# A change to a kernel

A Trainium2 kernel in raw Bass. Each change is traced through the code before it is run; then its result is given, and at the end why.

## The inputs

The reference program's inputs, by name, type and shape:

~~~text
x: float32 [32, 128, 256]
ctx_1024: float32 [32, 128, 256]
g_xattn: float32 [1]
g_ffn: float32 [1]
L0_xattn_wq_w: float32 [256, 256]
L0_xattn_wq_b: float32 [256]
L0_xattn_wk_w: float32 [256, 256]
L0_xattn_wk_b: float32 [256]
L0_xattn_wv_w: float32 [256, 256]
L0_xattn_wv_b: float32 [256]
L0_xattn_dense_w: float32 [256, 256]
L0_xattn_dense_b: float32 [256]
L0_ffn_router_w: float32 [256, 14]
L0_ffn_w1: float32 [14, 256, 512]
L0_ffn_b1: float32 [14, 512]
L0_ffn_w2: float32 [14, 512, 256]
L0_ffn_b2: float32 [14, 256]
~~~

## The kernel

This version passes the check below. Parts that the changes do not touch are left out, as marked.

~~~python
from contextlib import ExitStack
import numpy as np
import concourse.bass as bass
from concourse import mybir
P = 128
B = 32
D = 256
DC = D // P
H = 16
DH = D // H
HQ = 4
QUADS = H // HQ
RT = 32
HT = RT // DH
VB = 32
HG = H // DC
E = 14
F = 512
FC = F // P
TOK = B * P
REGION = TOK + P
SLOTS = (TOK - E) // P + E
R = 5
IDLE_ROWS = (SLOTS - TOK // P) * P
ROW = 2 * D
NEG = -1.0e9
EPS = 1e-5
NO_TOKEN = TOK
NAMES = E * REGION + IDLE_ROWS
LOGIT = D
RANK = LOGIT + 16
HEAD_OF = [ch * HG + HT * q + v for q in range(QUADS) for ch in range(DC) for v in range(HT)]
B1_AT = DC * F
B2_AT = B1_AT + FC
UPW = B2_AT + D
# ... lines 36 to 39 left out
ALU = mybir.AluOpType
ACT = mybir.ActivationFunctionType
AX_X = mybir.AxisListType.X
CONST_COLS = {}
# ... lines 44 to 66 left out
    def __init__(self, i, k):
        self.i, self.k = i, k
        self.n = i * 4 + k
        self.slot = k % 4
        self.par = k % 2
        self.round = i + k // 4
        self.static = isinstance(i, int)
    def ok(self, last=B - 1):
        return not self.static or 0 <= self.n <= last
    def back(self, k):
        return Batch(self.i, self.k - k)
def wait(eng, sem, value):
    if isinstance(value, int) and value <= 0:
        return
    eng.wait_ge(sem, value)
def run_steps(eng, step, deepest=9):
    first = -(-deepest // 4)
    for t in range(4 * first):
        step(Batch(0, t))
    with eng.Fori(first, B // 4) as i:
        for j in range(4):
            step(Batch(i, j))
    for t in range(B, B + deepest):
        step(Batch(B // 4, t - B))
def flamingo_kernel(nc, x, ctxt, gates, wq, wk, wv, wd, bqk, bv, bd, rw, w1b, w2, consts, out):
    token_rows = nc.dram_tensor("token_rows", [TOK + P, ROW], F32, kind="Internal").ap()
    token_names = nc.dram_tensor("token_names", [NAMES, 2], I32, kind="Internal").ap()
    x_view = x.rearrange("b s d -> s b d")
    out_rows = out.rearrange("b s d -> (b s) d")
    with ExitStack() as ctx:
        def sb(name, shape, dt=F32):
            return ctx.enter_context(nc.sbuf_tensor(name, shape, dt))
        def sem(name):
            return ctx.enter_context(nc.semaphore(name))
        w_ring = sb("w_ring", [P, R, UPW])
        W2 = sb("W2", [P, E, FC, D])
        C = sb("C", [P, consts.shape[1]])
        def const(name):
            a, b = CONST_COLS[name]
            return C[:, a:b]
        ident = const("ident")
        later_bf = sb("later_bf", [P, HQ, RT], BF16)
        rows_of_bf = sb("rows_of_bf", [P, P // RT, P], BF16)
        before_bf = sb("before_bf", [P, P], BF16)
        ones_bf = sb("ones_bf", [P, P], BF16)
        rows = sb("rows", [P, 4, ROW])
        gate_raw = sb("gate_raw", [P, 2])
        gate = sb("gate", [P, 2])
        half = sb("half", [P, 1])
        logits = sb("logits", [P, 4, E])
        onehot = sb("onehot", [P, 2, E], BF16)
        pair_seen = sb("pair_seen", [P, E], BF16)
        seen = sb("seen", [P, E], BF16)
# ... lines 120 to 134 left out
        stats2 = sb("stats2", [P, 4, 6])
        moments2 = sb("moments2", [P, 4, 2])
        rstd2 = sb("rstd2", [P, 4, 2])
# ... lines 138 to 140 left out
        ARENA = 16000
        arena = sb("arena", [P, ARENA])
        taken = [0]
        def part(n):
            taken[0] += n
            assert taken[0] <= ARENA, taken
            return arena[:, taken[0] - n:taken[0]]
        wq_sb = part(DC * D).rearrange("p (c n) -> p c n", c=DC)
        wk_sb = part(DC * D).rearrange("p (c n) -> p c n", c=DC)
        wv_sb = part(DC * D).rearrange("p (c n) -> p c n", c=DC)
        wd_sb = part(DC * D).rearrange("p (c n) -> p c n", c=DC)
        rw_sb = part(DC * E).rearrange("p (c n) -> p c n", c=DC)
        bqk_sb = part(2 * DC)
        bv_sb = part(DC)
        resid_bias = part(D)
# ... lines 156 to 161 left out
        k_t = part(D).rearrange("p (c s) -> p c s", c=DC)
        k_masked = part(2 * DC * HT * P).rearrange("p (r c v s) -> p r c v s", r=2, c=DC, v=HT)
# ... lines 164 to 169 left out
        bd_rep = attn_t
        bv_rep = x_biased[:, 3, :].rearrange("p (c s) -> p c s", c=DC)
# ... lines 172 to 192 left out
        bank = [ctx.enter_context(nc.psum_tensor(f"bank{k}", [P, 512], F32)) for k in range(8)]
        hid_bank = [bank[k] for k in (0, 1, 2, 6, 7)]
        small_loaded = sem("small_loaded")
        consts_loaded = sem("consts_loaded")
        attn_w_loaded = sem("attn_w_loaded")
        experts_loaded = sem("experts_loaded")
        x_loaded = [sem(f"x_loaded{r}") for r in range(4)]
        c_loaded = [sem(f"c_loaded{r}") for r in range(4)]
        idle_written = sem("idle_written")
        setup_pool = sem("setup_pool")
        tanh_done = sem("tanh_done")
        consts_cast = sem("consts_cast")
        bv_spread = sem("bv_spread")
        out_bias_done = sem("out_bias_done")
        resid_bias_ready = sem("resid_bias_ready")
# ... lines 208 to 215 left out
        k_masked_ready = sem("k_masked_ready")
# ... lines 217 to 219 left out
        rstd2_ready = sem("rstd2_ready")
        scores_ready = sem("scores_ready")
# ... lines 222 to 224 left out
        k_ready = sem("k_ready")
# ... lines 226 to 231 left out
        wd_scaled = sem("wd_scaled")
# ... lines 233 to 240 left out
        stats2_done = sem("stats2_done")
        moments2_ready = sem("moments2_ready")
        rstd2_step = sem("rstd2_step")
        h_ready = sem("h_ready")
# ... lines 245 to 249 left out
        seen_ready = sem("seen_ready")
# ... lines 251 to 255 left out
        pool_waits = sem("pool_waits")
        vector_waits = sem("vector_waits")
        counts_done = sem("counts_done")
        table_step = sem("table_step")
# ... lines 260 to 266 left out
        base_ready = sem("base_ready")
# ... lines 268 to 272 left out
        block = ctx.enter_context(nc.Block())
        @block.sync
        def _(sp):
            sp.dma_start(C[:, :], consts).then_inc(consts_loaded, 16)
            def hold(sem_, value):
                wait(sp, sem_, value)
                if not isinstance(value, int):
                    sp.sem_inc(load_waits, 1)
            def load(b):
                hold(x_used, b.n - 3)
                hold(xn_ready, b.n - 3)
                sp.dma_start(x_in[:, b.slot, :], x_view[:, bass.ds(b.n, 1), :]
                             .rearrange("s b d -> s (b d)")).then_inc(x_loaded[b.slot], 16)
                hold(v_done, b.n - 3)
                sp.dma_start(c_in[:, b.slot, :, :].rearrange("p c s -> p (c s)"),
                             ctxt[:, bass.ds(b.n, 1), :].rearrange("p b n -> p (b n)")
                             ).then_inc(c_loaded[b.slot], 16)
            def store(b):
                hold(h_ready, b.n + 1)
                sp.dma_start(token_rows[bass.ds(b.n * P, P), :], rows[:, b.slot, :]).then_inc(row_stored[b.slot], 16)
            def step(t):
                if t.ok():
                    load(t)
                b = t.back(6)
                if b.ok():
                    store(b)
                if t.static and t.n == 0:
                    for dst, src in ((wq_sb, wq), (wk_sb, wk), (wv_sb, wv), (wd_sb, wd), (rw_sb, rw)):
                        sp.dma_start(dst, src).then_inc(attn_w_loaded, 16)
            run_steps(sp, step)
            for r in range(4):
                hold(name_stored[r], 16 * (B // 4) + 16)
            hold(tables_ready, 1)
            def load_names(r, s):
                row = sp.value_load(slot_rows[0:1, bass.ds(s, 1)], min_val=0, max_val=NAMES - P)
                sp.dma_start(slot_names[:, bass.ds(s, 1), :].rearrange("p s o -> p (s o)"), token_names[bass.ds(row, P), :]
                             ).then_inc(names_loaded[r], 16)
            def load_up(r, s):
                ex = sp.value_load(slot_expert[0:1, bass.ds(s, 1)], min_val=0, max_val=E - 1)
                sp.dma_start(w_ring[:, r, :], w1b[bass.ds(ex, 1), :, :].rearrange("e p n -> (e p) n")
                             ).then_inc(up_loaded[r], 16)
            for k in range(R):
                load_names(k, k)
                load_up(k, k)
            with sp.Fori(1, SLOTS // R) as i:
                for k in range(R):
                    hold(names_loaded[k], i * 16)
                    load_names(k, i * R + k)
                    hold(hid_t_ready, i * R + (k - R + 1))
                    hold(base_ready, i * R + (k - R + 1))
                    load_up(k, i * R + k)
        @block.gpsimd
        def _(pool):
            done = [0]
            def link(ins):
                done[0] += 1
                ins.then_inc(setup_pool, 1)
                pool.wait_ge(setup_pool, done[0])
            pool.memset(half[:, :], -0.5)
            pool.memset(values, 0.0)
            pool.memset(seen[:, :], 0.0)
            pool.memset(ones_bf[:, :], 1.0)
            link(pool.memset(rows[:, 3, :], 0.0))
            pool.dma_start(token_rows[TOK:TOK + P, :], rows[:, 3, :]).then_inc(idle_written, 16)
            no_names = k_masked.rearrange("p r c v s -> p (r c v s)").bitcast(I32)[:, 0:NAMES // P * 2]
            link(pool.memset(no_names, NO_TOKEN))
            blank = token_names.rearrange("(p n) o -> p (n o)", p=P)
            for r in range(4):
                n = slice(r * NAMES // P // 2, (r + 1) * NAMES // P // 2)
                pool.dma_start(blank[:, n], no_names[:, n]).then_inc(name_stored[r], 16)
            pool.wait_ge(idle_written, 16)
            for r in range(4):
                pool.wait_ge(name_stored[r], 16)
            pool.wait_ge(consts_loaded, 16)
            pool.wait_ge(resid_bias_ready, 1)
            def hold(sem_, value):
                wait(pool, sem_, value)
                if not isinstance(value, int):
                    pool.sem_inc(pool_waits, 1)
            def inverse_std(b, var, rs, counter, done_):
                pool.tensor_scalar(rs[:, b.slot, 0:1], var, EPS, None, ALU.add).then_inc(counter, 1)
                hold(counter, b.n + 1)
                pool.tensor_tensor(rs[:, b.slot, 1:2], rs[:, b.slot, 0:1], half[:, :], ALU.pow).then_inc(done_, 1)
            def step(t):
                a1, a2, c, h, g = t.back(1), t.back(2), t.back(4), t.back(5), t.back(9)
                if c.ok():
                    hold(rinv_ready, c.n + 1)
                    hold(mixed_done, t.n - 4)
                    for gr in range(DC):
                        ins = pool.tensor_copy(
                            rinv_rep[:, gr * P:(gr + 1) * P].rearrange("p (j e w) -> p j e w", j=HQ, e=HT),
                            rinv[:, gr * HG:(gr + 1) * HG].rearrange("p (e j o) -> p j e o", j=HQ, o=1)
                            .to_broadcast([P, HQ, HT, DH]))
                    ins.then_inc(rinv_rep_ready, 1)
                if h.ok():
                    hold(moments2_ready, h.n + 1)
                    inverse_std(h, moments2[:, h.slot, 1:2], rstd2, rstd2_step, rstd2_ready)
                if a1.ok():
                    hold(moments_ready, a1.n + 1)
                    inverse_std(a1, moments[:, a1.slot, 1:2], rstd, rstd_step, rstd_ready)
                if a2.ok():
                    hold(x_loaded[a2.slot], (a2.round + 1) * 16)
                    hold(x2_ready, a2.n - 3)
                    pool.tensor_tensor(x_biased[:, a2.slot, :], x_in[:, a2.slot, :], resid_bias,
                                       ALU.add).then_inc(x_used, 1)
                    hold(k_ready, a2.n + 1)
                    hold(scores_ready, a2.n - 1)
                    for ch in range(DC):
                        ins = pool.tensor_tensor(
                            k_masked[:, a2.par, ch, :, :],
                            k_t[:, ch, :].rearrange("p (o s) -> p o s", o=1).to_broadcast([P, HT, P]),
                            const("headmask").rearrange("p (v o) -> p v o", o=1).to_broadcast([P, HT, P]),
                            ALU.mult)
                    ins.then_inc(k_masked_ready, 1)
                if g.ok() and g.par == 1:
                    for b in (g.back(1), g):
                        hold(name_stored[b.slot], b.round * 16 + 16)
                        pool.tensor_copy(name[:, b.slot, 0:1],
                                         const("token")[:, bass.ds(b.n, 1)]).then_inc(token_written, 1)
                    hold(token_written, g.n + 1)
                    hold(pos_ready, g.n + 1)
                    hold(weight_ready, g.n + 1)
                    for b in (g.back(1), g):
                        pool.indirect_dma_start(
                            out=token_names, out_offset=bass.IndirectOffsetOnAxis(ap=pos[:, b.slot:b.slot + 1], axis=0),
                            in_=name[:, b.slot, :], in_offset=None).then_inc(name_stored[b.slot], 16)
            run_steps(pool, step)
            for r in range(4):
                hold(row_stored[r], 16 * (B // 4))
            hold(tables_ready, 1)
            def fetch(r, s, rnd):
                hold(names_loaded[r], rnd * 16 + 16)
                pool.tensor_copy(fetch_idx[:, r:r + 1], slot_names[:, bass.ds(s, 1), 0]).then_inc(fetch_named, 1)
                hold(fetch_named, s + 1)
                pool.indirect_dma_start(
                    out=g_rows[:, r, :], out_offset=None, in_=token_rows,
                    in_offset=bass.IndirectOffsetOnAxis(ap=fetch_idx[:, r:r + 1], axis=0)
                ).then_inc(rows_fetched[r], 16)
            def store(r, s):
                hold(idx_ready, s + 1)
                hold(out_ready, s + 1)
                pool.indirect_dma_start(
                    out=out_rows, out_offset=bass.IndirectOffsetOnAxis(ap=g_name[:, r, 0:1], axis=0),
                    in_=g_out[:, r, :], in_offset=None, bounds_check=TOK - 1, oob_is_err=False
                ).then_inc(out_stored[r], 16)
            for k in range(R):
                fetch(k, k, 0)
            with pool.Fori(0, SLOTS // R - 1) as i:
                for k in range(R):
                    store(k, i * R + k)
                    fetch(k, i * R + (k + R), i + 1)
            for k in range(R):
                store(k, SLOTS - R + k)
            for k in range(R):
                pool.wait_ge(out_stored[k], 16 * (SLOTS // R))
        @block.scalar
        def _(act):
            act.dma_start(gate_raw[:, :], gates.to_broadcast([P, 2])).then_inc(small_loaded, 16)
            act.dma_start(bqk_sb, bqk).then_inc(small_loaded, 16)
            act.dma_start(bv_sb, bv).then_inc(small_loaded, 16)
            act.dma_start(bd_rep, bd.to_broadcast([P, D])).then_inc(small_loaded, 16)
            act.wait_ge(small_loaded, 64)
            act.activation(gate[:, :], gate_raw[:, :], ACT.Tanh).then_inc(tanh_done, 1)
            for e in range(E):
                act.dma_start(W2[:, e, :, :].rearrange("p c n -> p (c n)"), w2[e]).then_inc(experts_loaded, 16)
            def step(t):
                a, b, d, e = t.back(2), t.back(3), t.back(6), t.back(7)
                def exponentials(q):
                    act.wait_ge(max_ready, b.n * 4 + (q + 1))
                    wait(act, probs_transposed, b.n * 4 + (q - 3))
                    for v in range(HQ):
                        h = q * HQ + v
                        ins = act.activation(probs[:, q, v, :], bank[q][:, v * P:(v + 1) * P], ACT.Exp,
                                             bias=negmax[:, b.par, h:h + 1], accum_out=rsum[:, b.par, h:h + 1])
                    ins.then_inc(probs_ready, 1)
                def transposed_probs(q):
                    act.wait_ge(probs_transposed, b.n * 4 + (q + 1))
                    wait(act, av_done, b.n)
                    act.activation(probs_t[:, q, :, :].rearrange("p v s -> p (v s)"),
                                   bank[4 + q % 2][:, :], ACT.Copy).then_inc(probs_t_scalar, 1)
                if a.ok() or d.ok():
                    lo, hi = (0 if a.ok() else DC), (4 if d.ok() else DC)
                    act.wait_ge(xh_transposed, t.n - 1)
                    wait(act, mixed_done, t.n - 4)
                    if a.ok():
                        wait(act, qk_done, a.n - 1)
                    act.activation(xh_t[:, t.par, lo:hi, :].rearrange("p c s -> p (c s)"),
                                   bank[6][:, lo * P:hi * P], ACT.Copy).then_inc(xh_ready, 1)
                if b.ok():
                    for q in range(3):
                        exponentials(q)
                if a.ok():
                    act.wait_ge(q_ready, a.n + 1)
                    wait(act, k_masked_ready, a.n)
                    for ch in range(DC):
                        ins = act.activation(k_t[:, ch, :], bank[6][:, (DC + ch) * P:(DC + ch + 1) * P],
                                             ACT.Identity, bias=bqk_sb[:, DC + ch:DC + ch + 1])
                    ins.then_inc(k_ready, 1)
                if b.ok():
                    exponentials(3)
                if a.ok():
                    act.wait_ge(v_done, a.n + 1)
                    wait(act, av_done, a.n - 3)
                    for e_ in range(HT):
                        ins = act.activation(values[:, a.slot, e_, :, e_ * DH:(e_ + 1) * DH],
                                             bank[0][:, e_ * P:(e_ + 1) * P].rearrange("p (h w) -> p h w", h=HG),
                                             ACT.Copy)
                    ins.then_inc(v_raw_ready, 1)
                if e.ok() and e.par == 1:
                    act.wait_ge(shifted_ready, e.n + 1)
                    act.activation(exp_logits[:, :, :], shifted[:, :, :], ACT.Exp).then_inc(exp_logits_ready, 2)
                if b.ok():
                    transposed_probs(2)
                    transposed_probs(3)
            run_steps(act, step)
            def gelu(k, s, rnd):
                act.wait_ge(up_loaded[k], rnd * 16 + 16)
                act.wait_ge(hid_done, s + 1)
                for ch in range(FC):
                    ins = act.activation(hid_t[:, k, ch, :], hid_bank[k][:, ch * P:(ch + 1) * P], ACT.Gelu,
                                         bias=w_ring[:, k, B1_AT + ch:B1_AT + ch + 1])
                ins.then_inc(hid_t_ready, 1)
            with act.Fori(0, SLOTS // R) as i:
                for k in range(R):
                    gelu(k, i * R + k, i)
        @block.vector
        def _(dve):
            dve.wait_ge(consts_loaded, 16)
            dve.tensor_copy(rows_of_bf[:, :, :].rearrange("p g q -> p (g q)"), const("rows_of"))
            dve.tensor_copy(later_bf[:, :, :], const("later").rearrange("p (o k) -> p o k", o=1)
                            .to_broadcast([P, HQ, RT]))
            dve.tensor_copy(before_bf[:, :], const("before")).then_inc(consts_cast, 1)
            dve.wait_ge(small_loaded, 64)
            dve.tensor_copy(bv_rep, bv_sb.rearrange("p (c o) -> p c o", o=1).to_broadcast([P, DC, P])
                            ).then_inc(bv_spread, 1)
            dve.wait_ge(out_bias_done, 1)
            dve.tensor_tensor(resid_bias, bank[7][:, 0:D], bd_rep, ALU.add).then_inc(bv_spread, 1)
            dve.wait_ge(bv_spread, 2)
            dve.wait_ge(tanh_done, 1)
            dve.tensor_scalar(resid_bias, resid_bias, gate[:, 0:1], None, ALU.mult).then_inc(resid_bias_ready, 1)
            dve.tensor_scalar(wd_sb, wd_sb, gate[:, 0:1], None, ALU.mult).then_inc(wd_scaled, 1)
            def step(t):
                a, a1, a2, b, c, h, e, f = t, t.back(1), t.back(2), t.back(3), t.back(4), t.back(5), t.back(7), t.back(8)
                def maxima(q):
                    dve.wait_ge(scores_ready, b.n + 1)
                    dve.tensor_reduce(negmax[:, b.par, q * HQ:(q + 1) * HQ],
                                      bank[q][:, :].rearrange("p (v k) -> p v k", v=HQ),
                                      axis=AX_X, op=ALU.max, negate=True).then_inc(max_ready, 1)
                def transposed_probs(q):
                    dve.wait_ge(probs_transposed, b.n * 4 + (q + 1))
                    wait(dve, av_done, b.n)
                    dve.tensor_copy(probs_t[:, q, :, :].rearrange("p v s -> p (v s)"),
                                    bank[4 + q % 2][:, :]).then_inc(probs_t_vector, 1)
                def normed(n, dst, src, mom, rs, ready, signal):
                    dve.wait_ge(ready, n.n + 1)
                    dve.tensor_scalar(dst, src, mom[:, n.slot, 0:1], rs[:, n.slot, 1:2],
                                      ALU.subtract, ALU.mult).then_inc(signal, 1)
                if b.ok():
                    maxima(0)
# ... lines 532 to 534 left out
                if b.ok():
                    for q in range(1, QUADS):
                        maxima(q)
                mixed = c.ok() or e.ok() or (f.ok() and f.par == 1)
                if mixed:
                    dve.wait_ge(mixed_done, t.n - 3)
                if c.ok():
                    ins = dve.tensor_copy(rinv_t, bank[5][:, 0:D])
                    ins.then_inc(rinv_t_ready, 1)
                if a.ok():
                    dve.wait_ge(stats_done, a.n + 1)
                    dve.sem_inc(vector_waits, 1)
                    dve.bn_aggr(moments[:, a.slot, :], stats[:, a.slot, :]).then_inc(moments_ready, 1)
                if c.ok():
                    dve.wait_ge(rinv_t_ready, c.n + 1)
                    dve.wait_ge(av_done, c.n + 1)
                    wait(dve, dense_done, c.n)
                    dve.tensor_tensor(attn_t, bank[7][:, 0:D], rinv_t, ALU.mult).then_inc(attn_ready, 1)
                if mixed:
                    if e.ok():
# ... lines 555 to 565 left out
                if a2.ok():
                    dve.wait_ge(qk_done, a2.n + 1)
                    wait(dve, scores_ready, a2.n - 1)
                    for ch in range(DC):
# ... lines 570 to 572 left out
                if e.ok() and e.par == 1:
# ... lines 574 to 582 left out
                    dve.tensor_tensor(route_order[:, :, :], route_eq[:, :, :],
                                      const("first").rearrange("p (o e) -> p o e", o=1).to_broadcast([P, 2, E]),
                                      ALU.mult).then_inc(route_step, 1)
                    dve.wait_ge(route_step, base + 3)
                    dve.tensor_reduce(route_pick[:, :], route_order[:, :, :], axis=AX_X,
# ... lines 588 to 592 left out
                if c.ok():
# ... lines 594 to 596 left out
                    dve.tensor_tensor(rows[:, c.slot, D:2 * D], bank[7][:, D:2 * D], x_biased[:, c.slot, :],
                                      ALU.add).then_inc(x2_ready, 1)
                if b.ok():
                    transposed_probs(0)
                    transposed_probs(1)
                if a1.ok():
                    wait(dve, xh_transposed, a1.n - 1)
                    normed(a1, xn[:, a1.par, :], x_in[:, a1.slot, :], moments, rstd, rstd_ready, xn_ready)
                if c.ok():
                    dve.wait_ge(x2_ready, c.n + 1)
                    dve.bn_stats(stats2[:, c.slot, :], rows[:, c.slot, D:2 * D]).then_inc(stats2_done, 1)
                if b.ok():
                    dve.wait_ge(probs_ready, b.n * 4 + 4)
                    wait(dve, rinv_rep_ready, b.n)
                    dve.reciprocal(rinv[:, :], rsum[:, b.par, :]).then_inc(rinv_ready, 1)
                if h.ok():
                    normed(h, rows[:, h.slot, 0:D], rows[:, h.slot, D:2 * D], moments2, rstd2, rstd2_ready, h_ready)
                if f.ok() and f.par == 1:
                    base = (f.n - 1) * 4
                    dve.wait_ge(exp_logits_ready, f.n + 1)
                    dve.tensor_reduce(exp_sum[:, :], exp_logits[:, :, :], axis=AX_X,
                                      op=ALU.add).then_inc(route_step, 1)
                    dve.tensor_tensor(pair_seen[:, :], onehot[:, 0, :], onehot[:, 1, :],
                                      ALU.add).then_inc(route_step, 1)
                    dve.wait_ge(mixed_ready, t.n - 3)
                    dve.tensor_tensor(rank_at[:, :, :], rank_at[:, :, :], onehot[:, :, :],
                                      ALU.mult).then_inc(route_step, 1)
                    dve.wait_ge(route_step, base + 5)
                    dve.reciprocal(exp_inv[:, :], exp_sum[:, :]).then_inc(route_step, 1)
                    dve.wait_ge(route_step, base + 6)
                    dve.tensor_tensor(seen[:, :], seen[:, :], pair_seen[:, :], ALU.add).then_inc(seen_ready, 2)
                    dve.wait_ge(route_step, base + 7)
                    dve.tensor_reduce(pos_f[:, :], rank_at[:, :, :], axis=AX_X,
                                      op=ALU.add).then_inc(pos_summed, 2)
                    dve.wait_ge(route_step, base + 8)
                    for n in (f.back(1), f):
                        wait(dve, name_stored[n.slot], n.round * 16 + 16)
                    dve.tensor_scalar(name[:, f.slot - 1:f.slot + 1, 1].bitcast(F32),
                                      exp_inv[:, :], gate[:, 1:2], None, ALU.mult).then_inc(weight_ready, 2)
                    dve.wait_ge(pos_summed, f.n + 1)
                    dve.tensor_copy(pos[:, f.slot - 1:f.slot + 1], pos_f[:, :]).then_inc(pos_ready, 2)
                if c.ok():
                    dve.wait_ge(stats2_done, c.n + 1)
                    dve.sem_inc(vector_waits, 1)
                    dve.bn_aggr(moments2[:, c.slot, :], stats2[:, c.slot, :]).then_inc(moments2_ready, 1)
            run_steps(dve, step)
            done = [0]
            def link(ins):
                done[0] += 1
                ins.then_inc(table_step, 1)
                dve.wait_ge(table_step, done[0])
            def over_e(ap, n):
                return ap.rearrange("p (s o) -> p s o", o=1).to_broadcast([P, n, E])
            def over_s(ap):
                return ap.rearrange("p (o e) -> p o e", o=1).to_broadcast([P, SLOTS, E])
            dve.wait_ge(counts_done, 1)
            dve.memset(t_one, 1.0)
            link(dve.tensor_copy(t_cnt, bank[7][:, 0:E]))
# ... lines 655 to 659 left out
            link(dve.tensor_tensor(t_a, over_s(t_cum), over_e(const("slot"), SLOTS), ALU.is_le))
# ... lines 661 to 663 left out
            link(dve.tensor_tensor(t_c, const("slot"), t_c, ALU.subtract))
# ... lines 665 to 670 left out
            def up(r, s):
                dve.wait_ge(gx_transposed, s + 1)
                dve.tensor_copy(g_xt[:, r, :, :].rearrange("p c s -> p (c s)"), bank[3][:, 0:D]).then_inc(gx_ready, 1)
            def base(r, s, rnd):
                wait(dve, out_stored[r], rnd * 16)
                dve.tensor_copy(g_name[:, r, :], slot_names[:, bass.ds(s, 1), :].rearrange("p s o -> p (s o)")
                                ).then_inc(idx_ready, 1)
                dve.wait_ge(up_loaded[r], rnd * 16 + 16)
                dve.wait_ge(idx_ready, s + 1)
                dve.scalar_tensor_tensor(g_base[:, r, :], w_ring[:, r, B2_AT:B2_AT + D], g_name[:, r, 1:2].bitcast(F32),
                                         g_rows[:, r, D:2 * D], ALU.mult, ALU.add).then_inc(base_ready, 1)
            def result(r, s):
                dve.wait_ge(base_ready, s + 1)
                dve.wait_ge(y_done, s + 1)
                dve.scalar_tensor_tensor(g_out[:, r, :], bank[5][:, 0:D], g_name[:, r, 1:2].bitcast(F32),
                                         g_base[:, r, :], ALU.mult, ALU.add).then_inc(out_ready, 1)
            def slot(k, s, rnd, ahead=True):
                base(k, s, rnd)
                if ahead:
                    up((k + 2) % R, s + 2)
                result(k, s)
# ... lines 692 to 699 left out
                slot(k, SLOTS - R + k, SLOTS // R - 1, ahead=k + 2 < R)
        @block.tensor
        def _(pe):
            pe.wait_ge(attn_w_loaded, 16 * 5)
            pe.wait_ge(bv_spread, 1)
            for ch in range(DC):
                ins = pe.matmul(bank[7][:, 0:D], bv_rep[:, ch, :], wd_sb[:, ch, :], start=(ch == 0), stop=(ch == DC - 1))
            ins.then_inc(out_bias_done, 1)
            pe.wait_ge(resid_bias_ready, 1)
            pe.wait_ge(consts_cast, 1)
            pe.wait_ge(wd_scaled, 1)
            def step(t):
                a, b, c, d, e, f = (t.back(k) for k in (2, 3, 4, 6, 7, 8))
                def scores():
                    for g in range(P // RT):
                        for q in range(QUADS):
                            rt = slice(RT * q, RT * q + RT)
                            pe.matmul(bank[q][:, :].rearrange("p (v k) -> p v k", v=HQ)[:, :, g * RT:(g + 1) * RT],
                                      rows_of_bf[rt, g, :], later_bf[rt, :, :], start=(g == 0), stop=False)
                    for ch in range(DC):
                        for q in range(QUADS):
                            rt = slice(RT * q, RT * q + RT)
                            ins = pe.matmul(bank[q][:, ch * HT * P:(ch + 1) * HT * P], q_t[rt, b.par, ch, :],
                                            k_masked[rt, b.par, ch, :, :].rearrange("p v k -> p (v k)"),
                                            start=False, stop=(ch == DC - 1))
                    ins.then_inc(scores_ready, 1)
                def transpose_probs(q):
                    pe.wait_ge(probs_ready, b.n * 4 + (q + 1))
                    for v in range(HQ):
                        ins = pe.transpose(bank[4 + q % 2][:, v * P:(v + 1) * P], probs[:, q, v, :], ident)
                    ins.then_inc(probs_transposed, 1)
                def attend():
                    for q in range(QUADS):
                        g, e_ = q // HT, q % HT
                        for j in range(HQ):
                            ins = pe.matmul(bank[7][VB * j:VB * (j + 1), g * P:(g + 1) * P],
                                            values[:, c.slot, e_, g * HQ + j, :], probs_t[:, q, j, :],
                                            start=(e_ == 0), stop=(e_ == 1))
                    ins.then_inc(av_done, 1)
                if b.ok():
                    pe.wait_ge(q_ready, b.n + 1)
                    pe.wait_ge(k_masked_ready, b.n + 1)
                    pe.wait_ge(v_raw_ready, b.n + 1)
                    scores()
                if a.ok():
                    pe.wait_ge(xn_ready, a.n + 1)
                    for ch in range(DC):
                        ins = pe.transpose(bank[6][:, ch * P:(ch + 1) * P], xn[:, a.par, ch * P:(ch + 1) * P], ident)
                if d.ok():
                    pe.wait_ge(h_ready, d.n + 1)
                    if not a.ok():
                        pe.wait_ge(xh_ready, t.n - 2)
# ... lines 752 to 773 left out
                if f.ok() and f.par == 1:
                    pe.wait_ge(onehot_ready, f.n + 1)
                    wait(pe, seen_ready, f.n - 1)
                    if not b.ok():
                        pe.wait_ge(mixed_ready, t.n - 4)
# ... lines 779 to 785 left out
                if c.ok() or e.ok() or (f.ok() and f.par == 1):
                    ins.then_inc(mixed_done, 1)
                if a.ok():
                    pe.wait_ge(xh_ready, t.n - 1)
                    pe.wait_ge(c_loaded[a.slot], (a.round + 1) * 16)
                    for k, w in ((0, wq_sb), (1, wk_sb)):
                        for half_ in range(DC):
# ... lines 793 to 796 left out
                                                start=(ch == 0), stop=(ch == DC - 1))
                    ins.then_inc(qk_done, 1)
                if c.ok():
                    pe.wait_ge(attn_ready, c.n + 1)
                    for ch in range(DC):
                        ins = pe.matmul(bank[7][:, D:2 * D], attn_t[:, ch * P:(ch + 1) * P], wd_sb[:, ch, :],
                                        start=(ch == 0), stop=(ch == DC - 1))
# ... lines 804 to 807 left out
                        pe.wait_ge(mixed_ready, t.n - 3)
                    transpose_probs(1)
                if a.ok():
                    for ch in range(DC):
                        ins = pe.matmul(bank[0][:, 0:D], c_in[:, a.slot, ch, :], wv_sb[:, ch, :],
                                        start=(ch == 0), stop=(ch == DC - 1))
                    ins.then_inc(v_done, 1)
                if b.ok():
                    for q in (2, 3):
                        pe.wait_ge(probs_t_vector, b.n * 2 + (q - 1))
                        transpose_probs(q)
            run_steps(pe, step)
            pe.wait_ge(seen_ready, B)
            pe.matmul(bank[7][:, 0:E], ones_bf[:, :], seen[:, :], start=True, stop=True).then_inc(counts_done, 1)
            pe.wait_ge(tables_ready, 1)
            pe.wait_ge(experts_loaded, 16 * E)
            def up_in(r, s, rnd):
                pe.wait_ge(rows_fetched[r], rnd * 16 + 16)
                if not (isinstance(s, int) and s == 0):
                    pe.wait_ge(gx_ready, s)
                for ch in range(DC):
                    ins = pe.transpose(bank[3][:, ch * P:(ch + 1) * P], g_rows[:, r, ch * P:(ch + 1) * P], ident)
                ins.then_inc(gx_transposed, 1)
            def expert(s):
                return pe.value_load(slot_expert[0:1, bass.ds(s, 1)], min_val=0, max_val=E - 1)
            def up(r, s, rnd):
                pe.wait_ge(up_loaded[r], rnd * 16 + 16)
                pe.wait_ge(gx_ready, s + 1)
                for f in range(FC):
                    for ch in range(DC):
                        at = ch * F + f * P
                        ins = pe.matmul(hid_bank[r][:, f * P:(f + 1) * P], w_ring[:, r, at:at + P], g_xt[:, r, ch, :],
                                        start=(ch == 0), stop=(ch == DC - 1))
                ins.then_inc(hid_done, 1)
            def down(r, s):
                ex = expert(s)
                pe.wait_ge(hid_t_ready, s + 1)
                if not (isinstance(s, int) and s == 0):
                    pe.wait_ge(out_ready, s)
                for ch in range(FC):
                    ins = pe.matmul(bank[5][:, 0:D], hid_t[:, r, ch, :],
                                    W2[:, bass.ds(ex, 1), ch, :].rearrange("p e n -> p (e n)"),
                                    start=(ch == 0), stop=(ch == FC - 1))
                ins.then_inc(y_done, 1)
            def slot(k, s, rnd, left=R):
                if left > 2:
                    up_in((k + 2) % R, s + 2, rnd + (k + 2) // R)
                if left > 1:
                    up((k + 1) % R, s + 1, rnd + (k + 1) // R)
                down(k, s)
# ... lines 858 to 867 left out
def kernel(x, ctx_1024, g_xattn, g_ffn, L0_xattn_wq_w, L0_xattn_wq_b, L0_xattn_wk_w, L0_xattn_wk_b,
# ... lines 869 to 872 left out
    def in_chunks(w):
        return np.asarray(w).reshape(-1, P, w.shape[-1]).transpose(1, 0, 2)
    def column(v):
        return np.asarray(v).reshape(-1, P).T
    def dims(slots):
        return np.concatenate([np.arange(HEAD_OF[q * HQ + j] * DH, (HEAD_OF[q * HQ + j] + 1) * DH) for q, j in slots])
# ... lines 879 to 901 left out
    aps = [nc.dram_tensor(name, a.shape, mybir.dt.from_np(a.dtype), kind="ExternalInput").ap()
           for name, a in arrays.items()]
    out = nc.dram_tensor("out", (B, P, D), F32, kind="ExternalOutput").ap()
# ... lines 905 to 908 left out
~~~

## The check

Each version is built for the chip and then run in the instruction-level simulator with its race detector on. The run must end, and the outputs must be finite and agree with the reference within bounds. A version can fail by a data race, a semaphore race, a deadlock, NaN or inf, wrong values, a read of memory that it has not written, or a refusal by the build. The simulator fills memory that was never written with NaN and refuses most reads of bytes that still belong to an earlier tile. The race detector takes semaphore waits and drains, with what follows from them, as order. Queue order serves between TensorE's matmuls and transposes, except in the row-tile case below; on another engine it does not order a compute instruction's write after an earlier compute instruction's read, whatever the distance. It also counts as data races, when nothing orders them, two engines on one PSUM bank and 32-partition quadrant, reads included; two matmuls from different row tiles of one tiling mode into one bank and quadrant; and two Pool instructions in which different Q7 cores both read or both write the same 16 partitions, the cores being counted from each operand's start partition. A wait on an engine's compute instruction covers its earlier compute instructions. Most reads of SBUF or PSUM bytes last written under another tensor's name are refused, padding included.

## Change 1, to the kernel above

~~~diff
--- before.py
+++ after.py
@@ -194,7 +194,9 @@
         hid_bank = [bank[k] for k in (0, 1, 2, 6, 7)]
         small_loaded = sem("small_loaded")
         consts_loaded = sem("consts_loaded")
-        attn_w_loaded = sem("attn_w_loaded")
+        qk_w_loaded = sem("qk_w_loaded")
+        v_w_loaded = sem("v_w_loaded")
+        out_w_loaded = sem("out_w_loaded")
         experts_loaded = sem("experts_loaded")
         x_loaded = [sem(f"x_loaded{r}") for r in range(4)]
         c_loaded = [sem(f"c_loaded{r}") for r in range(4)]
@@ -273,7 +275,6 @@
         block = ctx.enter_context(nc.Block())
         @block.sync
         def _(sp):
-            sp.dma_start(C[:, :], consts).then_inc(consts_loaded, 16)
             def hold(sem_, value):
                 wait(sp, sem_, value)
                 if not isinstance(value, int):
@@ -293,12 +294,17 @@
             def step(t):
                 if t.ok():
                     load(t)
-                b = t.back(6)
+                if t.static and t.n == 0:
+                    sp.dma_start(C[:, :], consts).then_inc(consts_loaded, 16)
+                    for dst, src, loaded in ((wk_sb, wk, qk_w_loaded), (wq_sb, wq, qk_w_loaded), (wv_sb, wv, v_w_loaded),
+                                             (wd_sb, wd, out_w_loaded), (rw_sb, rw, out_w_loaded)):
+                        sp.dma_start(dst, src).then_inc(loaded, 16)
+                b = t.back(7)
                 if b.ok():
                     store(b)
-                if t.static and t.n == 0:
-                    for dst, src in ((wq_sb, wq), (wk_sb, wk), (wv_sb, wv), (wd_sb, wd), (rw_sb, rw)):
-                        sp.dma_start(dst, src).then_inc(attn_w_loaded, 16)
+                if t.static and 5 <= t.n < 12:
+                    for e in (2 * (t.n - 5), 2 * (t.n - 5) + 1):
+                        sp.dma_start(W2[:, e, :, :].rearrange("p c n -> p (c n)"), w2[e]).then_inc(experts_loaded, 16)
             run_steps(sp, step)
             for r in range(4):
                 hold(name_stored[r], 16 * (B // 4) + 16)
@@ -340,11 +346,6 @@
             for r in range(4):
                 n = slice(r * NAMES // P // 2, (r + 1) * NAMES // P // 2)
                 pool.dma_start(blank[:, n], no_names[:, n]).then_inc(name_stored[r], 16)
-            pool.wait_ge(idle_written, 16)
-            for r in range(4):
-                pool.wait_ge(name_stored[r], 16)
-            pool.wait_ge(consts_loaded, 16)
-            pool.wait_ge(resid_bias_ready, 1)
             def hold(sem_, value):
                 wait(pool, sem_, value)
                 if not isinstance(value, int):
@@ -353,6 +354,16 @@
                 pool.tensor_scalar(rs[:, b.slot, 0:1], var, EPS, None, ALU.add).then_inc(counter, 1)
                 hold(counter, b.n + 1)
                 pool.tensor_tensor(rs[:, b.slot, 1:2], rs[:, b.slot, 0:1], half[:, :], ALU.pow).then_inc(done_, 1)
+            def mask_keys(n):
+                hold(k_ready, n.n + 1)
+                hold(scores_ready, n.n - 1)
+                for ch in range(DC):
+                    ins = pool.tensor_tensor(
+                        k_masked[:, n.par, ch, :, :],
+                        k_t[:, ch, :].rearrange("p (o s) -> p o s", o=1).to_broadcast([P, HT, P]),
+                        const("headmask").rearrange("p (v o) -> p v o", o=1).to_broadcast([P, HT, P]),
+                        ALU.mult)
+                ins.then_inc(k_masked_ready, 1)
             def step(t):
                 a1, a2, c, h, g = t.back(1), t.back(2), t.back(4), t.back(5), t.back(9)
                 if c.ok():
@@ -370,20 +381,21 @@
                 if a1.ok():
                     hold(moments_ready, a1.n + 1)
                     inverse_std(a1, moments[:, a1.slot, 1:2], rstd, rstd_step, rstd_ready)
+                first = a2.static and a2.n == 0
+                if first:
+                    pool.wait_ge(idle_written, 16)
+                    for r in range(4):
+                        pool.wait_ge(name_stored[r], 16)
+                    pool.wait_ge(consts_loaded, 16)
+                    mask_keys(a2)
+                    pool.wait_ge(resid_bias_ready, 1)
                 if a2.ok():
                     hold(x_loaded[a2.slot], (a2.round + 1) * 16)
                     hold(x2_ready, a2.n - 3)
                     pool.tensor_tensor(x_biased[:, a2.slot, :], x_in[:, a2.slot, :], resid_bias,
                                        ALU.add).then_inc(x_used, 1)
-                    hold(k_ready, a2.n + 1)
-                    hold(scores_ready, a2.n - 1)
-                    for ch in range(DC):
-                        ins = pool.tensor_tensor(
-                            k_masked[:, a2.par, ch, :, :],
-                            k_t[:, ch, :].rearrange("p (o s) -> p o s", o=1).to_broadcast([P, HT, P]),
-                            const("headmask").rearrange("p (v o) -> p v o", o=1).to_broadcast([P, HT, P]),
-                            ALU.mult)
-                    ins.then_inc(k_masked_ready, 1)
+                    if not first:
+                        mask_keys(a2)
                 if g.ok() and g.par == 1:
                     for b in (g.back(1), g):
                         hold(name_stored[b.slot], b.round * 16 + 16)
@@ -419,8 +431,9 @@
                 fetch(k, k, 0)
             with pool.Fori(0, SLOTS // R - 1) as i:
                 for k in range(R):
+                    hold(base_ready, i * R + (k + 1))
+                    fetch(k, i * R + (k + R), i + 1)
                     store(k, i * R + k)
-                    fetch(k, i * R + (k + R), i + 1)
             for k in range(R):
                 store(k, SLOTS - R + k)
             for k in range(R):
@@ -433,8 +446,6 @@
             act.dma_start(bd_rep, bd.to_broadcast([P, D])).then_inc(small_loaded, 16)
             act.wait_ge(small_loaded, 64)
             act.activation(gate[:, :], gate_raw[:, :], ACT.Tanh).then_inc(tanh_done, 1)
-            for e in range(E):
-                act.dma_start(W2[:, e, :, :].rearrange("p c n -> p (c n)"), w2[e]).then_inc(experts_loaded, 16)
             def step(t):
                 a, b, d, e = t.back(2), t.back(3), t.back(6), t.back(7)
                 def exponentials(q):
@@ -497,20 +508,22 @@
                     gelu(k, i * R + k, i)
         @block.vector
         def _(dve):
-            dve.wait_ge(consts_loaded, 16)
-            dve.tensor_copy(rows_of_bf[:, :, :].rearrange("p g q -> p (g q)"), const("rows_of"))
-            dve.tensor_copy(later_bf[:, :, :], const("later").rearrange("p (o k) -> p o k", o=1)
-                            .to_broadcast([P, HQ, RT]))
-            dve.tensor_copy(before_bf[:, :], const("before")).then_inc(consts_cast, 1)
-            dve.wait_ge(small_loaded, 64)
-            dve.tensor_copy(bv_rep, bv_sb.rearrange("p (c o) -> p c o", o=1).to_broadcast([P, DC, P])
-                            ).then_inc(bv_spread, 1)
-            dve.wait_ge(out_bias_done, 1)
-            dve.tensor_tensor(resid_bias, bank[7][:, 0:D], bd_rep, ALU.add).then_inc(bv_spread, 1)
-            dve.wait_ge(bv_spread, 2)
-            dve.wait_ge(tanh_done, 1)
-            dve.tensor_scalar(resid_bias, resid_bias, gate[:, 0:1], None, ALU.mult).then_inc(resid_bias_ready, 1)
-            dve.tensor_scalar(wd_sb, wd_sb, gate[:, 0:1], None, ALU.mult).then_inc(wd_scaled, 1)
+            def cast_constants():
+                dve.wait_ge(consts_loaded, 16)
+                dve.tensor_copy(rows_of_bf[:, :, :].rearrange("p g q -> p (g q)"), const("rows_of"))
+                dve.tensor_copy(later_bf[:, :, :], const("later").rearrange("p (o k) -> p o k", o=1)
+                                .to_broadcast([P, HQ, RT]))
+                dve.tensor_copy(before_bf[:, :], const("before")).then_inc(consts_cast, 1)
+                dve.wait_ge(small_loaded, 64)
+                dve.tensor_copy(bv_rep, bv_sb.rearrange("p (c o) -> p c o", o=1).to_broadcast([P, DC, P])
+                                ).then_inc(bv_spread, 1)
+            def fold_gate():
+                dve.wait_ge(out_bias_done, 1)
+                dve.tensor_tensor(resid_bias, bank[7][:, 0:D], bd_rep, ALU.add).then_inc(bv_spread, 1)
+                dve.wait_ge(bv_spread, 2)
+                dve.wait_ge(tanh_done, 1)
+                dve.tensor_scalar(resid_bias, resid_bias, gate[:, 0:1], None, ALU.mult).then_inc(resid_bias_ready, 1)
+                dve.tensor_scalar(wd_sb, wd_sb, gate[:, 0:1], None, ALU.mult).then_inc(wd_scaled, 1)
             def step(t):
                 a, a1, a2, b, c, h, e, f = t, t.back(1), t.back(2), t.back(3), t.back(4), t.back(5), t.back(7), t.back(8)
                 def maxima(q):
@@ -535,6 +548,9 @@
                 if b.ok():
                     for q in range(1, QUADS):
                         maxima(q)
+                last = c.static and c.n == B - 1
+                if h.static and h.n == B - 1:
+                    normed(h, rows[:, h.slot, 0:D], rows[:, h.slot, D:2 * D], moments2, rstd2, rstd2_ready, h_ready)
                 mixed = c.ok() or e.ok() or (f.ok() and f.par == 1)
                 if mixed:
                     dve.wait_ge(mixed_done, t.n - 3)
@@ -602,14 +618,22 @@
                 if a1.ok():
                     wait(dve, xh_transposed, a1.n - 1)
                     normed(a1, xn[:, a1.par, :], x_in[:, a1.slot, :], moments, rstd, rstd_ready, xn_ready)
+                    if a1.static and a1.n == 0:
+                        cast_constants()
+                    if a1.static and a1.n == 1:
+                        fold_gate()
                 if c.ok():
                     dve.wait_ge(x2_ready, c.n + 1)
                     dve.bn_stats(stats2[:, c.slot, :], rows[:, c.slot, D:2 * D]).then_inc(stats2_done, 1)
+                if c.ok() and last:
+                    dve.wait_ge(stats2_done, c.n + 1)
+                    dve.sem_inc(vector_waits, 1)
+                    dve.bn_aggr(moments2[:, c.slot, :], stats2[:, c.slot, :]).then_inc(moments2_ready, 1)
                 if b.ok():
                     dve.wait_ge(probs_ready, b.n * 4 + 4)
                     wait(dve, rinv_rep_ready, b.n)
                     dve.reciprocal(rinv[:, :], rsum[:, b.par, :]).then_inc(rinv_ready, 1)
-                if h.ok():
+                if h.ok() and not (h.static and h.n == B - 1):
                     normed(h, rows[:, h.slot, 0:D], rows[:, h.slot, D:2 * D], moments2, rstd2, rstd2_ready, h_ready)
                 if f.ok() and f.par == 1:
                     base = (f.n - 1) * 4
@@ -635,7 +659,7 @@
                                       exp_inv[:, :], gate[:, 1:2], None, ALU.mult).then_inc(weight_ready, 2)
                     dve.wait_ge(pos_summed, f.n + 1)
                     dve.tensor_copy(pos[:, f.slot - 1:f.slot + 1], pos_f[:, :]).then_inc(pos_ready, 2)
-                if c.ok():
+                if c.ok() and not last:
                     dve.wait_ge(stats2_done, c.n + 1)
                     dve.sem_inc(vector_waits, 1)
                     dve.bn_aggr(moments2[:, c.slot, :], stats2[:, c.slot, :]).then_inc(moments2_ready, 1)
@@ -700,14 +724,6 @@
                 slot(k, SLOTS - R + k, SLOTS // R - 1, ahead=k + 2 < R)
         @block.tensor
         def _(pe):
-            pe.wait_ge(attn_w_loaded, 16 * 5)
-            pe.wait_ge(bv_spread, 1)
-            for ch in range(DC):
-                ins = pe.matmul(bank[7][:, 0:D], bv_rep[:, ch, :], wd_sb[:, ch, :], start=(ch == 0), stop=(ch == DC - 1))
-            ins.then_inc(out_bias_done, 1)
-            pe.wait_ge(resid_bias_ready, 1)
-            pe.wait_ge(consts_cast, 1)
-            pe.wait_ge(wd_scaled, 1)
             def step(t):
                 a, b, c, d, e, f = (t.back(k) for k in (2, 3, 4, 6, 7, 8))
                 def scores():
@@ -736,12 +752,21 @@
                                             values[:, c.slot, e_, g * HQ + j, :], probs_t[:, q, j, :],
                                             start=(e_ == 0), stop=(e_ == 1))
                     ins.then_inc(av_done, 1)
+                if b.static and b.n == 0:
+                    pe.wait_ge(out_w_loaded, 16 * 2)
+                    pe.wait_ge(bv_spread, 1)
+                    for ch in range(DC):
+                        ins = pe.matmul(bank[7][:, 0:D], bv_rep[:, ch, :], wd_sb[:, ch, :], start=(ch == 0), stop=(ch == DC - 1))
+                    ins.then_inc(out_bias_done, 1)
+                    pe.wait_ge(consts_cast, 1)
                 if b.ok():
                     pe.wait_ge(q_ready, b.n + 1)
                     pe.wait_ge(k_masked_ready, b.n + 1)
                     pe.wait_ge(v_raw_ready, b.n + 1)
                     scores()
                 if a.ok():
+                    if a.static and a.n == 0:
+                        pe.wait_ge(consts_loaded, 16)
                     pe.wait_ge(xn_ready, a.n + 1)
                     for ch in range(DC):
                         ins = pe.transpose(bank[6][:, ch * P:(ch + 1) * P], xn[:, a.par, ch * P:(ch + 1) * P], ident)
@@ -786,6 +811,8 @@
                 if c.ok() or e.ok() or (f.ok() and f.par == 1):
                     ins.then_inc(mixed_done, 1)
                 if a.ok():
+                    if a.static and a.n == 0:
+                        pe.wait_ge(qk_w_loaded, 16 * 2)
                     pe.wait_ge(xh_ready, t.n - 1)
                     pe.wait_ge(c_loaded[a.slot], (a.round + 1) * 16)
                     for k, w in ((0, wq_sb), (1, wk_sb)):
@@ -797,6 +824,8 @@
                                                 start=(ch == 0), stop=(ch == DC - 1))
                     ins.then_inc(qk_done, 1)
                 if c.ok():
+                    if c.static and c.n == 0:
+                        pe.wait_ge(wd_scaled, 1)
                     pe.wait_ge(attn_ready, c.n + 1)
                     for ch in range(DC):
                         ins = pe.matmul(bank[7][:, D:2 * D], attn_t[:, ch * P:(ch + 1) * P], wd_sb[:, ch, :],
@@ -808,6 +837,8 @@
                         pe.wait_ge(mixed_ready, t.n - 3)
                     transpose_probs(1)
                 if a.ok():
+                    if a.static and a.n == 0:
+                        pe.wait_ge(v_w_loaded, 16)
                     for ch in range(DC):
                         ins = pe.matmul(bank[0][:, 0:D], c_in[:, a.slot, ch, :], wv_sb[:, ch, :],
                                         start=(ch == 0), stop=(ch == DC - 1))
@@ -817,8 +848,10 @@
                         pe.wait_ge(probs_t_vector, b.n * 2 + (q - 1))
                         transpose_probs(q)
             run_steps(pe, step)
-            pe.wait_ge(seen_ready, B)
-            pe.matmul(bank[7][:, 0:E], ones_bf[:, :], seen[:, :], start=True, stop=True).then_inc(counts_done, 1)
+            pe.matmul(bank[7][:, 0:E], ones_bf[:, :], seen[:, :], start=True, stop=False)
+            for r in range(2):
+                ins = pe.matmul(bank[7][:, 0:E], ones_bf[:, :], onehot[:, r, :], start=False, stop=(r == 1))
+            ins.then_inc(counts_done, 1)
             pe.wait_ge(tables_ready, 1)
             pe.wait_ge(experts_loaded, 16 * E)
             def up_in(r, s, rnd):
~~~

### Trace

**Step 1. The hunks, in order.**
- `attn_w_loaded` splits into `qk_w_loaded`, `v_w_loaded` and `out_w_loaded`.
- SP: the `C` load moves behind `load(0)`, `store` moves from `back(6)` to `back(7)`, and the W2 loads move here at t=5..11.
- Pool: the setup waits move to t=2, and `mask_keys` for batch 0 runs ahead of `resid_bias_ready`.
- Pool tail: `fetch` runs ahead of `store`, behind `base_ready`.
- ACT: the W2 loads are removed.
- DVE: setup becomes `cast_constants` (t=1) and `fold_gate` (t=2). The last batch's `bn_aggr` and `normed` move earlier.
- PE: the setup matmul into bank 7 moves to t=3, and the weight waits move to first use.
- PE tail: `seen_ready` is no longer awaited. The counts become three matmuls over `seen` and `onehot`.

**Step 2. Weight semaphores.** `qk_w_loaded` gets 2×16, and PE waits for 32 at a.n=0 (t=2) before the first q/k matmul. `v_w_loaded` gets 16, awaited before `wv_sb` is read. `out_w_loaded` gets 32, awaited in full at b.n=0 (t=3), before `wd_sb` is read and before any later use of `rw_sb`. Each wait is for the full total, so the Trainium skill's page "DMA: Bandwidth & Descriptors", where only the full count means that the data has landed, is satisfied.

**Step 3. SP steps.** `run_steps` makes t=0..11 static, so t=5..11 loads experts 0,1 up to 12,13: 14 DMAs, or 224, which equals `16 * E`. The epilogue's t=32..40 fails `t.n < 12`. `store` at `back(7)` covers batches 0..4, then 5..24 in the loop, then 25..31 (t=38). Does the later store starve DVE? DVE at step t reuses the rows slot of batch t-8, stored at SP step t-1. That step's load waits only for counts of t-4, and its store waits for `h_ready` t-7, from DVE step t-3. No cycle arises. The exact `row_stored` wait lies in left-out lines.

**Step 4. Can the moved setup deadlock?**
- DVE t=1 signals `xn_ready` 1, then runs `cast_constants` and reaches `bv_spread` 1.
- PE t=2 transposes, multiplies and signals `qk_done` 1. ACT supplies `xh_ready` 1.
- DVE t=2 handles `qk_done` 1 and `xn_ready` 2, then waits on `out_bias_done` in `fold_gate`.
- PE t=3 begins with the bias matmul, needing only `out_w_loaded` and `bv_spread` 1, and signals `out_bias_done`.
- PE's scores then need `k_masked_ready` 1. Pool gives that at t=2 before `pool.wait_ge(resid_bias_ready, 1)`, so Pool does not hold PE.

SP's `load(4)` needs `x_used` 1, which follows `resid_bias_ready`. The chain runs through.

**Step 5. Overlays and constants.** `bv_rep` is `x_biased[:, 3, :]`. Pool writes slot 3 at t=5, long after `resid_bias_ready`, which follows PE's read. `bd_rep` is `attn_t`, rewritten at t=4 after `bv_spread` 2 was awaited. `no_names` lies in `k_masked`, and `mask_keys(a2)` comes after the `name_stored` waits. `ident` is guarded by `consts_loaded` at a.n=0, and the bf16 constants by `consts_cast` before `scores()`. `half` and `values` were set before the fifth memset, whose `link` wait covers them.

**Step 6. Bank 7 after the bias matmul.** Could PE overwrite bank 7 while `fold_gate` reads it? The first `attend` is for c.n=0, at t=4. Before it, PE waits for `k_masked_ready` 2, which Pool signals only after `resid_bias_ready`. The DVE read is ordered first. `wd_scaled` precedes the dense matmul at c.n=0.

**Step 7. The last batch on DVE.** At t=35 `last` holds, and `bn_aggr` follows `bn_stats` with its `stats2_done` 32 wait. At t=36 the early `normed` waits for `rstd2_ready` 32, which Pool gives from `moments2_ready` 32. PE's read of the same rows slot (batch 27, t=33) precedes `mixed_done` 32, which DVE awaited at t=35. Each increment still happens once, which settles the counts.

**Step 8. Pool tail.** `fetch` of s+R overwrites `g_rows[:, r]` and `fetch_idx`. The readers of `g_rows[:, r]` are PE's `up_in(s)` and DVE's `base(s)`. `base_ready` s+1 covers `base(s)`, and `up(s)`, which waited for `gx_transposed` s+1, came earlier on DVE. For i=0, k=0, `base_ready` ≥ 1 is reached without any store, because `out_stored` is awaited at 0. In the next round `base(5)` needs `store(0)`, which Pool issues right after `fetch(5)`. The order is sound.

**Step 9. The counts matmul.** The old lines were `pe.wait_ge(seen_ready, B)` and one matmul over `seen`. The new first matmul reads `seen[:, :]` with no wait, and two more add `onehot[:, 0]` and `onehot[:, 1]`. This is a right count only if `seen` then stops at batch 29. Who writes `seen` last? At t=39 f.n=31 and par=1, and DVE still runs the unchanged line `dve.tensor_tensor(seen[:, :], seen[:, :], pair_seen[:, :], ALU.add).then_inc(seen_ready, 2)`. No guard for the last pair was added.

**Step 10. Is that write ordered with PE's read?** PE's t=39 block waits `seen_ready` for f.n-1 = 30, the update for batches 28 and 29. It then signals `mixed_done`. The mixed steps are t=4..39, so this is increment 36. DVE at t=39 waits for `mixed_done` 36, waits for `mixed_ready` 36, and later writes `seen`. So the write follows PE's mixed matmuls of t=39.

PE afterwards has nothing to wait on at t=39 or t=40: the remaining blocks hang on a, b or c, all past batch 31. It goes straight to the tail matmul. The left-out lines 779-785 come before or at the `mixed_done` increment, so a wait there cannot cover a DVE write that itself needs increment 36.

**Step 11. The other direction.** Could DVE's write wait for the read? Its waits are `exp_logits_ready`, `mixed_ready`, `route_step`. None follows `counts_done`, which is awaited only after `run_steps`. PE's read of `seen` and DVE's write of the same bytes therefore have no order either way. The Trainium skill's "Trainium Architecture — The Big Picture" says that engines synchronise only through semaphores. Should DVE's write land first, the last pair would also be counted twice.

**Step 12. The rest of the tail.** `onehot` is covered by `onehot_ready` 32, awaited at t=39. The three matmuls share one `start=True` on bank 7, so accumulation is well formed.

**Step 13. Weighing.** The moved setup, the split semaphores and the Pool reorder hold. The unordered `seen` access exists on every schedule and should be reported before any wrong count shows in the outputs. The forecast is a data race between the first counts matmul and DVE's last `seen` update, with wrong values as the weaker alternative.

Verdict before the run: it fails with a data race (chance of passing: 5 in 100).

### Result

The version failed with a data race.

~~~text
RaceCondition: Single-core race (core 0)
WRITE(seen) without proper synchronization with prior op READ(seen) which is PE instruction #2499, but this WRITE is only synchronized with PE instructions through #2498.
Prior Instruction I-5364 :  PE Matmult out=[dt.float32@bank7_set:[[512, 128], [1, 14]]] in=[dt.bfloat16@seen_set:[[14, 128], [1, 14]], dt.bfloat16@ones_bf_set:[[128, 128], [1, 128]]] start_tensor_calc=True stop_tensor_calc=False tile_size=(128, 128) tile_position=(0, 0) 
Current Instruction I-3421 : DVE TensorTensor out=[dt.bfloat16@seen_set:[[14, 128], [1, 14]]] in=[dt.bfloat16@seen_set:[[14, 128], [1, 14]], dt.bfloat16@pair_seen_set:[[14, 128], [1, 14]]] op=AluOpType.add  update:S[seen_ready]+=2
~~~

## Trying a fix

Steps 9 to 11 found it. READ(seen), PE #2499, is the first counts matmul, I-5364; WRITE(seen), I-3421, is DVE's last `seen` update, ordered only through PE #2498. The `onehot` matmuls already count that pair, so the repair can omit the update; restoring the wait would count it twice.

~~~diff
--- before.py
+++ after.py
@@ -649,5 +649,6 @@
                     dve.reciprocal(exp_inv[:, :], exp_sum[:, :]).then_inc(route_step, 1)
                     dve.wait_ge(route_step, base + 6)
-                    dve.tensor_tensor(seen[:, :], seen[:, :], pair_seen[:, :], ALU.add).then_inc(seen_ready, 2)
+                    if not (f.static and f.n == B - 1):
+                        dve.tensor_tensor(seen[:, :], seen[:, :], pair_seen[:, :], ALU.add).then_inc(seen_ready, 2)
                     dve.wait_ge(route_step, base + 7)
                     dve.tensor_reduce(pos_f[:, :], rank_at[:, :, :], axis=AX_X,
~~~

With the last update gone, `seen` stops at batch 29, which PE's t=39 wait for `seen_ready` 30 covers, and the two `onehot` matmuls add batches 30 and 31 once. `seen_ready` ends at 30; no printed wait asks for more, and `route_step` keeps its counts. A left-out wait for 32 would deadlock, and the race may have hidden a fault in the reordered Pool tail. Both look unlikely. Chance of passing: 90 in 100.

The patched version passed the check.

The run confirms that skipping the last update removes the race and that the outputs stay within bounds; the patched version was not run on a chip. The patch cures the fault: it adds no wait and keeps the early counts matmuls. It gives up no overlap and no part of the change; the last pair's `pair_seen` sum is still computed, though nothing printed then uses it. No left-out wait for `seen_ready` 32 blocked the run.

## Why change 1 failed

The rule is in the check's text: semaphore waits and drains, with what follows from them, order accesses on two engines. Before the change, `pe.wait_ge(seen_ready, B)` protected these lines by holding the tail read until the last update.

A chip can be harmed: the skill's architecture page has engines synchronise only through semaphores, so if the update lands first the last pair is counted twice (not run).

The trace in hindsight. The forecast was right. Step 10 decided it, with step 9 naming the write left in place and step 11 closing the other direction. Recounted: mixed steps t=4..39 give increment 36; DVE awaits 39-3=36; PE's last `seen_ready` wait is 31-1=30; expert loads are 7×2=14, or 224. Step 11's list omits `mixed_done`, which step 10 supplies. Step 10 bounds the left-out lines by the `mixed_done` increment instead of guessing at them; step 3 leaves the exact `row_stored` wait open. The patched version keeps the moved setup, split weight semaphores and Pool reorder, and its pass settles those doubts for the simulator only. The double count of step 11 appears in no run; the patch removes it with the write.

To carry over. When a reader stops waiting for the last update of an accumulator and adds the final contribution itself, check that the producer also skips that last update, or makes it only after the read is known to be done; otherwise the write is both unordered with the read and able to be counted twice.
